# A change to a kernel

A Trainium2 kernel in raw Bass. Each change is traced through the code before it is run; then its result is given, and at the end why.

## The inputs

From the reference program:

~~~python
kernel_name = 'mk_gnn_resnorm_d2_gnn_r8_0d7f06'
~~~

The reference program's inputs, by name, type and shape:

~~~text
x: float32 [12500, 128]
src: int32 [212500]
dst: int32 [212500]
edge_attr_128: float32 [212500, 128]
L0_gnn_WQ: float32 [128, 128]
L0_gnn_WK: float32 [128, 128]
L0_gnn_WV: float32 [128, 128]
L0_gnn_WE: float32 [128, 128]
L0_gnn_bn_gamma: float32 [128]
L0_gnn_bn_beta: float32 [128]
L1_gnn_W: float32 [128, 128]
L1_gnn_att_src: float32 [128]
L1_gnn_att_dst: float32 [128]
L1_gnn_bias_gat: float32 [128]
L1_gnn_W1: float32 [128, 128]
L1_gnn_b1: float32 [128]
L1_gnn_g1: float32 [128]
L1_gnn_be1: float32 [128]
L1_gnn_W2: float32 [128, 128]
L1_gnn_b2: float32 [128]
L1_gnn_g2: float32 [128]
L1_gnn_be2: float32 [128]
~~~

## The kernel

This version passes the check below. Parts that the changes do not touch are left out, as marked.

~~~python
from contextlib import ExitStack
import concourse.bass as bass
from concourse import mybir
F32 = mybir.dt.float32
I32 = mybir.dt.int32
ALU = mybir.AluOpType
ACT = mybir.ActivationFunctionType
AX = mybir.AxisListType.X
P = 128
D = 128
H = 8
DH = D // H
# ... lines 13 to 18 left out
CE = 512
K = CE // P
U, V = 8, 16
B = 8
STAGES = 3
NC = -(-(-(-E // CE)) // V) * V
# ... lines 25 to 29 left out
LAST = E - (NC - 1) * CE
# ... lines 31 to 37 left out
LEAD = 2
# ... lines 39 to 41 left out
ROW0 = 2 * D + H
# ... lines 43 to 48 left out
    def __init__(self, eng, sem, start=0):
        self.eng, self.sem, self.start, self.n = eng, sem, start, 0
# ... lines 51 to 56 left out
def lead(eng, sems, by):
    for sem in sems:
        eng.sem_inc(sem, by)
# ... lines 60 to 108 left out
def row(ap, i):
    entry = ap[bass.ds(i, 1)]
    return entry.rearrange("a p k d -> p (a k) d") if len(ap.shape) == 4 else entry.rearrange("a p k -> p (a k)")
def before(i, slot, each, slots):
    return (i - slot) * (each // slots)
def landed(i, slot, each, slots):
    return before(i, slot, each, slots) + each
def build(nc, xt, xk, src_cols, dst_rows, dst_cols, edges, weights, vectors, out):
    with ExitStack() as ctx:
        def sb(name, shape, dt=F32):
            return ctx.enter_context(nc.sbuf_tensor(name, shape, dt))
        def dram(name, shape, dt=F32):
            return nc.dram_tensor(name, shape, dt, kind="Internal").ap()
        m = {}
        m["q_table"] = dram("q_table", [NP, D])
        m["kv_table"] = dram("kv_table", [NP, 2 * D])
        m["xl_table"] = dram("xl_table", [NP, ROW1])
        m["ad_row"] = dram("ad_row", [NP])
        m["x1t_table"] = dram("x1t_table", [P, NP])
        m["den_rows"] = dram("den_rows", [H, NP])
        m["inv_rows"] = dram("inv_rows", [H, NP])
        m["den_row1"] = dram("den_row1", [NP])
        m["inv_row1"] = dram("inv_row1", [NP])
        m["local_table"] = dram("local_table", [NC, CE])
        m["base_table"] = dram("base_table", [NC], I32)
        m["far_table"] = dram("far_table", [NC], I32)
        m["acc"] = sb("acc", [P, 2, NP])
        m["dst_local"] = sb("dst_local", [P, NC, K])
        m["base_row"] = sb("base_row", [P, NC + 1], I32)
        m["w"] = sb("w", [P, 7, D])
        m["vec"] = sb("vec", [P, 11])
        m["ident"] = sb("ident", [P, P])
        m["iota"] = sb("iota", [P, W])
        m["shifts"] = sb("shifts", [P, SHIFTS])
        m["used"] = []
        m["passed"] = ctx.enter_context(nc.semaphore("passed"))
        m["rows_in"] = [ctx.enter_context(nc.semaphore(f"rows_in{i}")) for i in range(V)]
        m["power"] = sb("power", [P, T])
        edges0(nc, m, xk, src_cols, dst_rows, dst_cols, edges, weights, vectors)
        far_windows0(nc, m, src_cols, edges)
        m["third"] = sb("third", [P, NP])
        nodes0(nc, m, xt)
        edges1(nc, m, src_cols)
        far_windows1(nc, m, src_cols)
        nodes1(nc, m, out)
def edges0(nc, m, xk, src_cols, dst_rows, dst_cols, edges, weights, vectors):
    with ExitStack() as ctx:
        sem = lambda name: counted(nc, ctx, m, name)
        sb = lambda name, shape, dt=F32: ctx.enter_context(nc.sbuf_tensor(name, shape, dt))
        ps = lambda name, shape: ctx.enter_context(nc.psum_tensor(name, shape, F32))
        acc = m["acc"]
        weights_in, rows_in, cols_in = sem("weights_in"), sem("rows_in"), sem("cols_in")
        xk_in = [sem(f"xk_in{piece}") for piece in range(len(XK_PIECES))]
        base_ready, base_stored, base_back = sem("base_ready"), sem("base_stored"), sem("base_back")
        ident_zero, made, step, scratch_free = sem("ident_zero"), sem("made"), sem("pro_step"), sem("scratch_free")
        projected, taken = sem("projected"), sem("taken")
        kv_stored = [sem(f"kv_stored{s}") for s in range(STAGES)]
        q_stored = [sem(f"q_stored{s}") for s in range(2)]
        rows = acc[0:CR, 0, 0:CJ * CE].rearrange("p (j e) -> p j e", e=CE)
        low = acc[0:CR, 0, CJ * CE:2 * CJ * CE].rearrange("p (j e) -> p j e", e=CE)
        rows_i = acc[0:CR, 0, 2 * CJ * CE:3 * CJ * CE].bitcast(I32).rearrange("p (j e) -> p j e", e=CE)
        cols_i = acc[:, 0, 3 * CJ * CE:3 * CJ * CE + NC * K].bitcast(I32).rearrange("p (c k) -> p c k", k=K)
        nodes_x = acc[:, 1, :].rearrange("p (g k q) -> p g k q", k=T, q=P)
        base_f = sb("base_f", [P, CJ])
        base_i = sb("base_i", [P, CJ], I32)
        far_f = sb("far_f", [P, CJ])
        far_i = sb("far_i", [P, CJ], I32)
        base_all_i = sb("base_all_i", [P, NC], I32)
        base_all = sb("base_all", [P, NC])
        far_row = sb("far_row", [P, NC + 1])
        kv_out = sb("kv_out", [P, STAGES, T, 2 * D])
        q_out = sb("q_out", [P, 2, T, D])
        kv_rows = m["kv_table"].rearrange("(g p k) d -> g p (k d)", k=T, p=P)
        q_rows = m["q_table"].rearrange("(g p k) d -> g p (k d)", k=T, p=P)
        src_in = [sem(f"src_in{i}") for i in range(2)]
        edge_in = [sem(f"edge_in{u}") for u in range(4)]
        window_in = [sem(f"window_in{u}") for u in range(4)]
        kv_in = m["rows_in"][0:U]
        local_in = [sem(f"local_in{u}") for u in range(4)]
        local_ready, local_stored, line_made = sem("local_ready"), sem("local_stored"), sem("line_made")
# ... lines 189 to 195 stand in the diff
        qw = sb("qw", [W, 4, D])
        local = sb("local", [W, 4, CE])
        line = sb("line", [P, 1])
        kv = sb("kv_g", [P, U, K, ROW0])
        hot = sb("hot", [P, 4, K, W])
        hott = sb("hott", [W, 2, CE])
        prod = sb("prod", [P, CE])
        score = sb("score", [P, 2, K * H])
        sums = sb("sums", [W, 2, D + H])
        ps_pair = ps("ps_pair", [P, 2, 2, CE])
# ... lines 206 to 212 stand in the diff
        @block.sync
        def _(sp):
            sp.dma_start(rows_i, dst_rows.rearrange("(p j) e -> p j e", j=CJ)).then_inc(rows_in, 16)
            sp.dma_start(cols_i, dst_cols).then_inc(cols_in, 16)
            def load_src(first, i):
                sp.dma_start(idx[:, i], src_cols[:, bass.ds(first, B * K)]).then_inc(src_in[i], 16)
            def load_edges(c, u):
                sp.dma_start(eat[:, u % 4], edges[bass.ds(c, 1)].rearrange("a d e -> d (a e)")).then_inc(edge_in[u % 4], 16)
            bases = base_registers(sp, regs, V, "sp0_base")
            def load_window(u, j):
                base = known_base(nc, sp, bases[j])
                sp.dma_start(qw[:, u % 4], m["q_table"][bass.ds(base, W), :]).then_inc(window_in[u % 4], 16)
            def load_local(c, u):
                sp.dma_start(local[:, u % 4], m["local_table"][bass.ds(c, 1), :].partition_broadcast(W)).then_inc(local_in[u % 4], 16)
            load_src(0, 0)
            load_src(B * K, 1)
            sp.wait_ge(base_ready, 1)
            sp.dma_start(m["base_table"].rearrange("(p j) -> p j", j=CJ), base_i[0:CR, :]).then_inc(base_stored, 16)
            sp.dma_start(m["far_table"].rearrange("(p j) -> p j", j=CJ), far_i[0:CR, :]).then_inc(base_stored, 16)
            def store_kv(g):
                sp.wait_ge(taken, 2 * g + 2)
                sp.dma_start(kv_rows[g], kv_out[:, g % STAGES].rearrange("p k d -> p (k d)")).then_inc(kv_stored[g % STAGES], 16)
            sp.wait_ge(local_ready, 1)
            sp.dma_start(m["local_table"].rearrange("(p j) e -> p j e", j=CJ), low).then_inc(local_stored, 16)
            for g in range(6):
                store_kv(g)
            sp.wait_ge(base_stored, 32)
            sp.dma_start(m["base_row"][0:1, 0:NC], m["base_table"].unsqueeze(0)).then_inc(base_back, 16)
            sp.dma_start(m["base_row"][FAR_ROW:FAR_ROW + 1, 0:NC], m["far_table"].unsqueeze(0)).then_inc(base_back, 16)
            sp.dma_start(base_all_i[:], m["base_table"].partition_broadcast(P)).then_inc(base_back, 16)
            for g in range(6, NG):
                store_kv(g)
            sp.wait_ge(local_stored, 16)
            for u in range(4):
                load_local(u, u)
                load_edges(u, u)
            for g in range(NG):
                sp.wait_ge(taken, 2 * NG + g + 1)
                sp.dma_start(q_rows[g], q_out[:, g % 2].rearrange("p k d -> p (k d)")).then_inc(q_stored[g % 2], 16)
            sp.wait_ge(base_back, 48)
            for s in range(2):
                sp.wait_ge(q_stored[s], 16 * ((NG + 1 - s) // 2))
            load_bases(sp, m, bases[0:4], 0)
            for u in range(4):
                load_window(u, u)
            def body(c, v, peeled):
                if v == 0:
                    load_bases(sp, m, bases[0:V - 4] if peeled else bases, c + 4)
                sp.wait_ge(spread, c + 1 + LEAD)
                if not (peeled and c + 4 >= NC):
                    load_local(c + 4, v)
                    load_edges(c + 4, v)
                    load_window(v, v)
                if v % B == 5 and not (peeled and c + 11 >= NC):
                    sp.wait_ge(kv_in[7], landed(c, v % U, 16 * K, U))
                    load_src((c - v) * K + (v // B + 2) * (B * K), v // B)
            over_chunks(sp, body, NC, V)
        @block.gpsimd
        def _(pool):
            nc.gpsimd.memset(m["ident"][:], 0.0).then_inc(ident_zero, 1)
            pool.wait_ge(ident_zero, 1)
            nc.gpsimd.affine_select(out=m["ident"][:], in_=m["ident"][:], compare_op=ALU.not_equal, fill=1.0,
                                    base=0, pattern=[[-1, P]], channel_multiplier=1).then_inc(made, 1)
            nc.gpsimd.iota(m["iota"][:], pattern=[[1, W]], base=0, channel_multiplier=0,
                           allow_small_or_imprecise_dtypes=True).then_inc(made, 1)
            nc.gpsimd.iota(m["shifts"][:], pattern=[[W, SHIFTS]], base=0, channel_multiplier=0,
                           allow_small_or_imprecise_dtypes=True).then_inc(made, 1)
            nc.gpsimd.memset(m["power"][:], -0.5).then_inc(made, 1)
            nc.gpsimd.iota(line[:], pattern=[[0, 1]], base=0, channel_multiplier=1,
                           allow_small_or_imprecise_dtypes=True).then_inc(made, 1)
            pool.wait_ge(scratch_free, 1)
            pool.wait_ge(local_stored, 16)
            nc.gpsimd.memset(acc[:, 0], 0.0).then_inc(clear, 1)
            def gather(c, v, last=False):
                u, i = v % U, v // B
                if u == 0:
                    pool.wait_ge(src_in[i], landed(c, v, 16, V))
                alone(pool, m["passed"])
                for k in range(-(-LAST // P) if last else K):
                    nc.gpsimd.indirect_dma_start(
                        out=kv[:, u, k, 0:2 * D], out_offset=None, in_=m["kv_table"],
                        in_offset=bass.IndirectOffsetOnAxis(ap=idx[:, i, u * K + k:u * K + k + 1],
                                                            axis=0)).then_inc(kv_in[u], 16)
            for s in range(STAGES):
                pool.wait_ge(kv_stored[s], 16 * (-(-(NG - s) // STAGES)))
            for u in range(U):
                gather(u, u)
            def body(c, v, peeled):
                pool.wait_ge(summed, c + 1 + LEAD)
                gather(c + U, (v + U) % V, peeled and c + U == NC - 1)
            over_chunks(pool, body, NC - U, V)
            pool.wait_ge(made, 5)
            pool.wait_ge(clear, 1)
        @block.tensor
        def _(pe):
            lead(pe, [spread, summed, turned], LEAD)
            wkv = m["w"][:, WK:WV + 1, :].rearrange("p a d -> p (a d)")
            pe.wait_ge(weights_in, 32)
            for g in range(NG):
                for piece, (first, end) in enumerate(XK_PIECES):
                    if g == first:
                        pe.wait_ge(xk_in[piece], 16)
                if g >= 2:
                    pe.wait_ge(taken, 2 * g - 2)
                for k in range(T):
                    mm = nc.tensor.matmul(ps_pair[:, g % 2, k // 2, at(k % 2, 2 * D)], nodes_x[:, g, k], wkv, start=True, stop=True)
                    if k % 2 == 1:
                        mm.then_inc(projected, 1)
            for g in range(NG):
                pe.wait_ge(taken, 2 * NG - 2 + g // 2 * 2 if g < 4 else 2 * NG + g - 3)
                for k in range(T):
                    mm = nc.tensor.matmul(ps_pair[:, 1 - g % 4 // 2, g % 2, at(k, D)], nodes_x[:, g, k], m["w"][:, WQ], start=True, stop=True)
                mm.then_inc(projected, 1)
            pe.wait_ge(made, 5)
            pe.wait_ge(taken, 3 * NG)
            def spread_out(c, u, first=False):
                b = u % 2
                pe.wait_ge(edge_in[u % 4], landed(c, u % 4, 16, 4))
                if not first:
                    pe.wait_ge(gated, c - 1 + LEAD)
                for k in range(K):
                    nc.tensor.matmul(ps_eh[:, b, k], eat[:, u % 4, at(k, P)], m["w"][:, WE], start=True, stop=True)
                pe.wait_ge(window_in[u % 4], landed(c, u % 4, 16, 4))
                pe.wait_ge(hott_ready, c + 1)
                for k in range(K):
                    mm = nc.tensor.matmul(ps_q[:, b, k], hott[:, b, at(k, P)], qw[:, u % 4], start=True, stop=True)
                mm.then_inc(spread, 1)
            def sum_up(c, u):
# ... lines 341 to 346 stand in the diff
                                          start=(k == 0), stop=(k == K - 1))
                mm.then_inc(summed, 1)
            def turn_sums(c, u):
                b = u % 2
                pe.wait_ge(sums_out, c + 1 + LEAD)
                pe.wait_ge(added, c - 1 + LEAD)
                alone(pe, m["passed"])
                nc.tensor.matmul(ps_turn[:, b, 0:W], sums[:, b, 0:D], m["ident"][0:W, 0:W], start=True, stop=True)
                nc.tensor.matmul(ps_turn[0:H, b, W:2 * W], sums[:, b, D:D + H], m["ident"][0:W, 0:W],
                                 start=True, stop=True).then_inc(turned, 1)
            spread_out(0, 0, True)
            spread_out(1, 1, True)
            def body(c, u, peeled):
                sum_up(c, u)
                if not (peeled and c + 2 >= NC):
                    spread_out(c + 2, (u + 2) % U)
                turn_sums(c, u)
            over_chunks(pe, body, NC, U)
        @block.scalar
        def _(act):
            act.dma_start(m["w"][:], weights).then_inc(weights_in, 16)
# ... lines 368 to 374 stand in the diff
                for half in range(2):
                    act.wait_ge(projected, 2 * g + half + 1)
                    nc.scalar.activation(kv_out[:, g % STAGES, 2 * half:2 * half + 2].rearrange("p k d -> p (k d)"),
                                         ps_pair[:, g % 2, half], ACT.Identity).then_inc(taken, 1)
            for g in range(NG):
                if g >= 2:
                    act.wait_ge(q_stored[g % 2], 16 * (g // 2))
                act.wait_ge(projected, 2 * NG + g + 1)
                nc.scalar.activation(q_out[:, g % 2].rearrange("p k d -> p (k d)"), ps_pair[:, 1 - g % 4 // 2, g % 2],
                                     ACT.Identity, scale=DH ** -0.5).then_inc(taken, 1)
            def keep_sums(c, u):
                b = u % 2
                act.wait_ge(summed, c + 1 + LEAD)
                act.wait_ge(turned, c - 1 + LEAD)
# ... lines 389 to 396 stand in the diff
                if not (peeled and c + 1 >= NC):
                    weigh(c + 1, (u + 1) % U)
            over_chunks(act, body, NC, U)
        @block.vector
        def _(dve):
            do = Steps(dve, step).ordered
            dve.wait_ge(rows_in, 16)
            do(nc.vector.tensor_copy(rows, rows_i))
            do(nc.vector.tensor_scalar(low, rows, 0.0, FAR, ALU.is_lt, ALU.mult))
            do(nc.vector.tensor_tensor(low, low, rows, ALU.add))
            do(nc.vector.tensor_reduce(base_f[0:CR, :], low, AX, ALU.min))
            do(nc.vector.tensor_reduce(far_f[0:CR, :], rows, AX, ALU.max))
            do(nc.vector.tensor_copy(base_i[0:CR, :], base_f[0:CR, :]))
            do(nc.vector.tensor_tensor(far_f[0:CR, :], far_f[0:CR, :], base_f[0:CR, :], ALU.subtract))
            nc.vector.tensor_copy(far_i[0:CR, :], far_f[0:CR, :]).then_inc(base_ready, 1)
            dve.wait_ge(base_ready, 1)
            nc.vector.tensor_tensor(low, rows, base_f[0:CR, :].unsqueeze(2).to_broadcast([CR, CJ, CE]),
                                    ALU.subtract).then_inc(local_ready, 1)
            dve.wait_ge(cols_in, 16)
            do(nc.vector.tensor_copy(m["dst_local"][:], cols_i))
            dve.sem_inc(scratch_free, 1)
            dve.wait_ge(base_back, 48)
            do(nc.vector.tensor_copy(base_all[:], base_all_i[:]))
            do(nc.vector.tensor_tensor(m["dst_local"][:], m["dst_local"][:],
                                       base_all[:].unsqueeze(2).to_broadcast([P, NC, K]), ALU.subtract))
            reach = far_row[FAR_ROW:FAR_ROW + 1]
            do(nc.vector.tensor_copy(reach[:, 0:NC], m["base_row"][FAR_ROW:FAR_ROW + 1, 0:NC]))
            do(nc.vector.tensor_reduce(reach[:, NC:NC + 1], reach[:, 0:NC], AX, ALU.max))
            do(nc.vector.tensor_copy(m["base_row"][FAR_ROW:FAR_ROW + 1, NC:NC + 1], reach[:, NC:NC + 1]))
            dve.wait_ge(made, 5)
            do(nc.vector.memset(ps_turn[:, :, 0:2 * W], 0.0))
            do(nc.vector.tensor_copy(ps_iota, m["iota"][:]))
            lead(dve, [gated, added], LEAD)
            def one_hot(c, u):
                nc.vector.tensor_tensor(hot[:, u % 4],
                                        m["dst_local"][:, bass.ds(c, 1), :].rearrange("p a k -> p (a k)")
                                        .unsqueeze(2).to_broadcast([P, K, W]),
                                        ps_iota.unsqueeze(1).to_broadcast([P, K, W]),
                                        ALU.is_equal).then_inc(hot_ready, 1)
            def one_hot_turned(c, u):
                dve.wait_ge(local_in[u % 4], landed(c, u % 4, 16, 4))
                nc.vector.tensor_scalar(hott[:, u % 2], local[:, u % 4], line[0:W], None, ALU.is_equal).then_inc(hott_ready, 1)
            def attend(c, u):
                b = u % 2
                short = 16 * (K - -(-LAST // P)) if isinstance(c, int) and c == NC - 1 else 0
                flat = lambda v: v.rearrange("p k d -> p (k d)")
                dve.wait_ge(spread, c + 1 + LEAD)
                dve.wait_ge(kv_in[u], landed(c, u, 16 * K, U) - short)
                nc.vector.tensor_tensor(prod[:].rearrange("p (k d) -> p k d", d=D), ps_q[:, b],
                                        kv[:, u, :, 0:D], ALU.mult).then_inc(mult, 1)
# ... lines 447 to 452 stand in the diff
                nc.vector.tensor_scalar(score[:, b], score[:, b], CLIP, -CLIP, ALU.min, ALU.max).then_inc(scored, 1)
# ... lines 454 to 460 stand in the diff
                b = u % 2
                window = acc[:, 0:2, bass.ds(known_base(nc, dve, bases[u]), W)]
                dve.wait_ge(turned, c + 1 + LEAD)
                dve.wait_ge(added, c + LEAD)
                nc.vector.tensor_tensor(window, window, ps_turn[:, b, 0:2 * W].rearrange("p (a w) -> p a w", w=W),
                                        ALU.add).then_inc(added, 1)
            for c in range(3):
                one_hot(c, c)
            one_hot_turned(0, 0)
            one_hot_turned(1, 1)
            dve.wait_ge(projected, 3 * NG)
            nc.vector.memset(acc[:, 1], ATTN_EPS).then_inc(clear, 1)
            attend(0, 0)
            one_hot_turned(2, 2)
            value(0, 0)
            dve.wait_ge(clear, 2)
            def body(c, u, peeled):
                if u == 0:
                    load_bases(dve, m, bases, c)
                if not (peeled and c + 1 >= NC):
                    attend(c + 1, (u + 1) % U)
                if not (peeled and c + 3 >= NC):
                    one_hot(c + 3, (u + 3) % U)
                    one_hot_turned(c + 3, (u + 3) % U)
                if not (peeled and c + 1 >= NC):
                    value(c + 1, (u + 1) % U)
                add_up(c, u)
            over_chunks(dve, body, NC, U)
def far_windows0(nc, m, src_cols, edges):
    with ExitStack() as ctx:
        sem = lambda name: counted(nc, ctx, m, name)
        sb = lambda name, shape, dt=F32: ctx.enter_context(nc.sbuf_tensor(name, shape, dt))
        ps = lambda name, shape: ctx.enter_context(nc.psum_tensor(name, shape, F32))
        src_in, edge_in, kv_in = sem("far0_src_in"), sem("far0_edge_in"), sem("far0_kv_in")
        hot_ready, turned, copied = sem("far0_hot_ready"), sem("far0_turned"), sem("far0_copied")
        spread, scored, weighed = sem("far0_spread"), sem("far0_scored"), sem("far0_weighed")
        valued, summed, added, step = sem("far0_valued"), sem("far0_summed"), sem("far0_added"), sem("far0_step")
        idx = sb("far0_idx", [P, K], I32)
        eat = sb("far0_eat", [P, CE])
        qw = sb("far0_qw", [W, D])
        kv = sb("far0_kv", [P, K, 2 * D])
        nodes = sb("far0_nodes", [P, W])
        hot = sb("far0_hot", [P, K, W])
        hott = sb("far0_hott", [W, CE])
        prod, score, pex = sb("far0_prod", [P, K, D]), sb("far0_score", [P, K * H]), sb("far0_pex", [P, K, H])
        ps_hott = ps("far0_ps_hott", [P, CE])
        ps_eh, ps_q, ps_sum = ps("far0_ps_eh", [P, K, D]), ps("far0_ps_q", [P, K, D]), ps("far0_ps_sum", [P, CE])
        block = ctx.enter_context(nc.Block())
        @block.sync
        def _(sp):
            def body(c, j, visit):
                sp.dma_start(idx[:], src_cols[:, at(c, K)]).then_inc(src_in, 16)
                base = window_base(nc, sp, m, c, j)
                sp.dma_start(qw[:], m["q_table"][bass.ds(base, W), :]).then_inc(edge_in, 16)
                sp.dma_start(eat[:], edges[bass.ds(c, 1)].rearrange("a d e -> d (a e)")).then_inc(edge_in, 16)
                sp.wait_ge(added, visit * 2)
            over_far_windows(sp, m, body)
        @block.gpsimd
        def _(pool):
            def body(c, j, visit):
                pool.wait_ge(src_in, visit * 16)
                alone(pool, m["passed"])
                for k in range(K):
                    nc.gpsimd.indirect_dma_start(
                        out=kv[:, k], out_offset=None, in_=m["kv_table"],
                        in_offset=bass.IndirectOffsetOnAxis(ap=idx[:, k:k + 1], axis=0)).then_inc(kv_in, 16)
            over_far_windows(pool, m, body)
        @block.tensor
        def _(pe):
            def body(c, j, visit):
                pe.wait_ge(edge_in, visit * 32)
                pe.wait_ge(hot_ready, visit)
                alone(pe, m["passed"])
                for k in range(K):
                    mm = nc.tensor.transpose(ps_hott[0:W, at(k, P)], hot[:, k], m["ident"][:])
                mm.then_inc(turned, 1)
                pe.wait_ge(copied, visit)
                alone(pe, m["passed"])
                for k in range(K):
                    nc.tensor.matmul(ps_q[:, k], hott[:, at(k, P)], qw[:], start=True, stop=True)
# ... lines 541 to 543 left out
                pe.wait_ge(valued, visit)
                alone(pe, m["passed"])
                for k in range(K):
                    nc.tensor.matmul(ps_sum[:, 0:W], kv[:, k, D:2 * D], hot[:, k], start=(k == 0), stop=(k == K - 1))
                for k in range(K):
                    mm = nc.tensor.matmul(ps_sum[0:H, W:2 * W], pex[:, k], hot[:, k], start=(k == 0), stop=(k == K - 1))
                mm.then_inc(summed, 1)
            over_far_windows(pe, m, body)
        @block.scalar
        def _(act):
            def body(c, j, visit):
# ... lines 555 to 557 left out
                nc.scalar.activation(pex[:].rearrange("p k h -> p (k h)"), score[:], ACT.Exp).then_inc(weighed, 1)
            over_far_windows(act, m, body)
        @block.vector
        def _(dve):
            dve.sem_inc(step, 4)
            def body(c, j, visit):
                do = Steps(dve, step, visit * 4).ordered
                do(nc.vector.tensor_tensor(nodes[:], m["iota"][:], m["shifts"][:, bass.ds(j, 1)].to_broadcast([P, W]),
                                           ALU.add))
                nc.vector.tensor_tensor(hot[:], m["dst_local"][:, bass.ds(c, 1), :].rearrange("p a k -> p (a k)")
                                        .unsqueeze(2).to_broadcast([P, K, W]),
                                        nodes[:].unsqueeze(1).to_broadcast([P, K, W]),
# ... lines 570 to 572 left out
                do(nc.vector.tensor_tensor(prod[:], ps_q[:], kv[:, :, 0:D], ALU.mult))
                do(nc.vector.tensor_tensor(prod[:], prod[:], ps_eh[:], ALU.mult))
                do(nc.vector.tensor_reduce(score[:], prod[:].rearrange("p k (h d) -> p (k h) d", d=DH), AX, ALU.add))
                nc.vector.tensor_scalar(score[:], score[:], CLIP, -CLIP, ALU.min, ALU.max).then_inc(scored, 1)
                dve.wait_ge(weighed, visit)
                values = kv[:, :, D:2 * D].rearrange("p k (h d) -> p k h d", d=DH)
                nc.vector.tensor_tensor(values, values, pex[:].unsqueeze(3).to_broadcast([P, K, H, DH]),
                                        ALU.mult).then_inc(valued, 1)
                base = window_base(nc, dve, m, c, j)
                window, weights = m["acc"][:, 0, bass.ds(base, W)], m["acc"][0:H, 1, bass.ds(base, W)]
                dve.wait_ge(summed, visit)
                nc.vector.tensor_tensor(weights, weights, ps_sum[0:H, W:2 * W], ALU.add).then_inc(added, 1)
                nc.vector.tensor_tensor(window, window, ps_sum[:, 0:W], ALU.add).then_inc(added, 1)
                dve.wait_ge(added, visit * 2)
# ... lines 587 to 602 left out
def nodes0(nc, m, xt):
    with ExitStack() as ctx:
        sem = lambda name: counted(nc, ctx, m, name)
        sb = lambda name, shape, dt=F32: ctx.enter_context(nc.sbuf_tensor(name, shape, dt))
        ps = lambda name, shape: ctx.enter_context(nc.psum_tensor(name, shape, F32))
# ... lines 608 to 639 left out
        ps_y = ps("ps_y", [P, 2, T, D])
        ps_x1t = ps("ps_x1t", [P, G])
        ps_xl = ps("ps_xl", [P, T, 2 * D])
        ps_xlt = ps("ps_xlt", [P, G])
        ps_logit = ps("ps_logit", [P, G])
        ps_ad = ps("ps_ad", [P, G])
        table = m["xl_table"].rearrange("(g k p) d -> g p k d", k=T, p=P)
        block = ctx.enter_context(nc.Block())
        den = sb("den0", [P, H * NP // P])
        def inverse_back(eng, heads):
            for piece, (first, end) in enumerate(PIECES):
                for h in heads:
                    eng.dma_start(acc[h * DH:(h + 1) * DH, 1, first * G:end * G],
                                  m["inv_rows"][h, first * G:end * G].partition_broadcast(DH)).then_inc(inv_in[piece], 16)
        @block.sync
        def _(sp):
            sp.dma_start(m["den_rows"], acc[0:H, 1, :]).then_inc(den_out, 16)
# ... lines 657 to 659 left out
            sp.dma_start(den[:], m["den_rows"].rearrange("h (a n) -> (h a) n", a=P // H)).then_inc(den_in, 16)
            sp.wait_ge(inverted, 1)
            sp.dma_start(m["inv_rows"].rearrange("h (a n) -> (h a) n", a=P // H), den[:]).then_inc(inv_out, 16)
            sp.wait_ge(inv_out, 16)
            inverse_back(sp, range(0, H, 2))
            lead(sp, [*x1t_out, *row_out], DMA_LEAD)
            def body(g, s):
# ... lines 667 to 670 left out
                sp.dma_start(m["ad_row"][at(g, G)].unsqueeze(0), ad[:, s]).then_inc(row_out[s], 16)
# ... lines 672 to 692 left out
        def _(pe):
            lead(pe, [x1_turned], LEAD)
# ... lines 695 to 730 left out
        def _(act):
            lead(act, [row_ready], LEAD)
            act.wait_ge(inv_out, 16)
            inverse_back(act, range(1, H, 2))
# ... lines 735 to 769 left out
        def _(dve):
            lead(dve, [taken, y_ready, kept], LEAD)
# ... lines 772 to 780 left out
            for piece, (first, end) in enumerate(PIECES):
                dve.wait_ge(inv_in[piece], 16 * H)
# ... lines 783 to 800 left out
            do(nc.vector.tensor_tensor(wa_both[:], wa[:, 0:1].to_broadcast([P, P]), wa[:, 1:2].to_broadcast([P, P]), ALU.add))
# ... lines 802 to 837 left out
def edges1(nc, m, src_cols):
    with ExitStack() as ctx:
        sem = lambda name: ctx.enter_context(nc.semaphore(name))
        sb = lambda name, shape, dt=F32: ctx.enter_context(nc.sbuf_tensor(name, shape, dt))
        ps = lambda name, shape: ctx.enter_context(nc.psum_tensor(name, shape, F32))
# ... lines 843 to 849 left out
        weighed, summed, rescaled, added, set_up = sem("weighed1"), sem("summed1"), sem("rescaled"), sem("added1"), sem("set_up")
# ... lines 851 to 863 left out
        ps_lg = ps("ps_lg", [P, 4, G])
        lg, fade = ps_lg[:, :, 0:K * W].rearrange("p b (k w) -> p b k w", w=W), ps_lg[:, :, K * W:(K + 1) * W]
        ps_tops = ps("ps_tops", [P, 2, G])
        ps_top, ps_max = ps_tops[:, :, 0:P], ps_tops[:, :, P:P + W]
        ps_sum = ps("ps_sum1", [P, 2, CE // 2])
        ps_iota = ps("ps_iota1", [P, G])[:, 0:W]
# ... lines 870 to 898 left out
        def _(pool):
# ... lines 900 to 910 left out
            def body(c, u, peeled):
                pool.wait_ge(summed, c + 1 + LEAD)
# ... lines 913 to 915 left out
        def _(pe):
            lead(pe, [summed], LEAD)
# ... lines 918 to 921 left out
            def spread_max(c, u):
                pe.wait_ge(column, c + 1)
                nc.tensor.matmul(ps_max[:, u % 2, 0:W], col[:, u % 2:u % 2 + 1].to_broadcast([W, P]),
                                 m["ident"][0:W, 0:W], start=True, stop=True).then_inc(spread, 1)
            def sum_up(c, u):
# ... lines 927 to 930 left out
                nc.tensor.matmul(ps_sum[:, b, W:2 * W], ones, pws[:, b], start=True, stop=True).then_inc(summed, 1)
# ... lines 932 to 945 left out
        def _(act):
            lead(act, [weighed], LEAD)
            bases = base_registers(act, regs, V + 2, "act1_base")
            def weigh(c, u, j, first=False):
# ... lines 950 to 952 left out
                if not first:
                    act.wait_ge(summed, c - 1 + LEAD)
                nc.scalar.copy(third[:, bass.ds(base, W)], newm[:, b]).then_inc(max_written, 1)
                nc.scalar.activation(fade[:, u % 4], drop[:, b], ACT.Exp)
                nc.scalar.activation(pw[:, b], lg[:, u % 4], ACT.Exp).then_inc(weighed, 1)
            def logits(c, u, first=False):
                if not first:
                    act.wait_ge(weighed, c - 3 + LEAD)
# ... lines 961 to 981 left out
        def _(dve):
# ... lines 983 to 985 left out
            def find_off(c, u):
# ... lines 987 to 989 left out
                nc.vector.tensor_tensor(off[:], m["dst_local"][:, bass.ds(c, 1), :].rearrange("p a k -> p (a k)")
                                        .unsqueeze(2).to_broadcast([P, K, W]),
                                        ps_iota.unsqueeze(1).to_broadcast([P, K, W]),
# ... lines 993 to 1015 left out
            def shift(c, u, running):
# ... lines 1017 to 1019 left out
                nc.vector.tensor_tensor(lg[:, u % 4], lg[:, u % 4], newm[:, b].unsqueeze(1).to_broadcast([P, K, W]),
                                        ALU.subtract).then_inc(shifted, 1)
            def sum_slots(c, u):
                dve.wait_ge(weighed, c + 1 + LEAD)
                nc.vector.tensor_reduce(pws[:, u % 2], pw[:, u % 2].rearrange("p k w -> p w k"), AX,
                                        ALU.add).then_inc(slots_summed, 1)
            def rescale(c, u, j):
                window = acc[:, 0:2, bass.ds(known_base(nc, dve, bases[j]), W)]
                dve.wait_ge(weighed, c + 1 + LEAD)
                nc.vector.tensor_tensor(window, window, fade[:, u % 4].unsqueeze(1).to_broadcast([P, 2, W]),
                                        ALU.mult).then_inc(rescaled, 1)
                return window
            def add_up(c, u, window):
                dve.wait_ge(rescaled, c + 1)
                dve.wait_ge(summed, c + 1 + LEAD)
                nc.vector.tensor_tensor(window, window, ps_sum[:, u % 2, 0:2 * W].rearrange("p (a w) -> p a w", w=W),
                                        ALU.add).then_inc(added, 1)
# ... lines 1037 to 1050 left out
            def body(c, u, peeled):
# ... lines 1052 to 1070 left out
                dve.wait_ge(added, c + 1)
            over_chunks(dve, body, NC, U)
def far_windows1(nc, m, src_cols):
    with ExitStack() as ctx:
        sem = lambda name: ctx.enter_context(nc.semaphore(name))
        sb = lambda name, shape, dt=F32: ctx.enter_context(nc.sbuf_tensor(name, shape, dt))
        ps = lambda name, shape: ctx.enter_context(nc.psum_tensor(name, shape, F32))
# ... lines 1078 to 1081 left out
        weighed, summed, added, step = sem("far1_weighed"), sem("far1_summed"), sem("far1_added"), sem("far1_step")
# ... lines 1083 to 1090 left out
        ps_top, ps_max, ps_sum = ps("far1_ps_top", [P, G]), ps("far1_ps_max", [P, G]), ps("far1_ps_sum", [P, CE])
# ... lines 1092 to 1094 left out
        def _(sp):
            def body(c, j, visit):
# ... lines 1097 to 1099 left out
                sp.wait_ge(added, visit)
# ... lines 1101 to 1112 left out
        def _(pe):
            pe.wait_ge(ones_set, 1)
            def body(c, j, visit):
# ... lines 1116 to 1119 left out
                nc.tensor.matmul(ps_max[:, 0:W], col[:].to_broadcast([W, P]), m["ident"][0:W, 0:W],
                                 start=True, stop=True).then_inc(spread, 1)
                pe.wait_ge(weighed, visit)
# ... lines 1123 to 1126 left out
                mm.then_inc(summed, 1)
            over_far_windows(pe, m, body)
        @block.scalar
        def _(act):
            def body(c, j, visit):
# ... lines 1132 to 1138 left out
                nc.scalar.activation(fade[:], drop[:], ACT.Exp)
                nc.scalar.copy(third[:, bass.ds(base, W)], newm[:])
                nc.scalar.activation(pw[:], lg[:], ACT.Exp).then_inc(weighed, 1)
            over_far_windows(act, m, body)
        @block.vector
        def _(dve):
            nc.vector.memset(ones[:], 1.0).then_inc(ones_set, 1)
            dve.sem_inc(step, 6)
            def body(c, j, visit):
                do = Steps(dve, step, visit * 6).ordered
                do(nc.vector.tensor_tensor(nodes[:], m["iota"][:], m["shifts"][:, bass.ds(j, 1)].to_broadcast([P, W]),
                                           ALU.add))
                do(nc.vector.tensor_tensor(off[:], m["dst_local"][:, bass.ds(c, 1), :].rearrange("p a k -> p (a k)")
                                           .unsqueeze(2).to_broadcast([P, K, W]),
                                           nodes[:].unsqueeze(1).to_broadcast([P, K, W]), ALU.not_equal))
# ... lines 1154 to 1164 left out
                nc.vector.tensor_tensor(lg[:], lg[:], newm[:].unsqueeze(1).to_broadcast([P, K, W]),
                                        ALU.subtract).then_inc(shifted, 1)
                window = acc[:, 0:2, bass.ds(base, W)]
                dve.wait_ge(weighed, visit)
                do(nc.vector.tensor_tensor(window, window, fade[:].unsqueeze(1).to_broadcast([P, 2, W]), ALU.mult))
                dve.wait_ge(summed, visit)
                nc.vector.tensor_tensor(window, window, ps_sum[:, 0:2 * W].rearrange("p (a w) -> p a w", w=W),
                                        ALU.add).then_inc(added, 1)
                dve.wait_ge(added, visit)
            over_far_windows(dve, m, body)
def nodes1(nc, m, out):
    with ExitStack() as ctx:
        sem = lambda name: ctx.enter_context(nc.semaphore(name))
        sb = lambda name, shape, dt=F32: ctx.enter_context(nc.sbuf_tensor(name, shape, dt))
        ps = lambda name, shape: ctx.enter_context(nc.psum_tensor(name, shape, F32))
# ... lines 1180 to 1207 left out
        ps_lin = ps("ps_lin", [P, 2, 512])
        ps_y = ps("ps_y1", [P, 2, T, D])
# ... lines 1210 to 1212 left out
        def _(sp):
            lead(sp, [*out_stored], DMA_LEAD)
            sp.dma_start(m["den_row1"].unsqueeze(0), acc[0:1, 1, :]).then_inc(den_out, 16)
# ... lines 1216 to 1249 left out
        def _(pe):
            lead(pe, [*lin, y_turned], LEAD)
# ... lines 1252 to 1271 left out
        def _(act):
            lead(act, [lin_out[0], normed], LEAD)
# ... lines 1274 to 1307 left out
        def _(dve):
            lead(dve, [y_ready, lin_out[1]], LEAD)
# ... lines 1310 to 1382 left out
def kernel(**inputs):
# ... lines 1384 to 1387 left out
    dst = np.pad(np.asarray(inputs["dst"]), (0, NC * CE - E), constant_values=-1)
    x = np.pad(np.asarray(inputs["x"]), ((0, NP - N), (0, 0)))
    arrays = {
        "xt": np.ascontiguousarray(x.T),
        "xk": np.ascontiguousarray(x.reshape(NG, P, T, D).transpose(3, 0, 2, 1)).reshape(P, NP),
        "src_cols": np.ascontiguousarray(np.pad(src, (0, NC * CE - E)).reshape(NC, K, P).transpose(2, 0, 1)).reshape(P, NC * K),
        "dst_rows": dst.reshape(NC, CE),
        "dst_cols": np.ascontiguousarray(dst.reshape(NC, K, P).transpose(2, 0, 1)),
        "edges": np.ascontiguousarray(np.pad(np.asarray(inputs["edge_attr_128"]), ((0, NC * CE - E), (0, 0)))
                                      .reshape(NC, CE, D).transpose(0, 2, 1)),
        "weights": np.ascontiguousarray(np.stack([np.asarray(inputs[n]) for n in _WEIGHTS], axis=1)),
# ... lines 1399 to 1407 left out
~~~

## The check

Each version is built for the chip and then run in the instruction-level simulator with its race detector on. The run must end, and the outputs must be finite and agree with the reference within bounds. A version can fail by a data race, a semaphore race, a deadlock, NaN or inf, wrong values, a read of memory that it has not written, or a refusal by the build. The simulator fills memory that was never written with NaN and refuses most reads of bytes that still belong to an earlier tile.

## Change 1, to the kernel above

~~~diff
--- before.py
+++ after.py
@@ -189,7 +189,7 @@
         hot_ready, hott_ready = sem("hot_ready"), sem("hott_ready")
         sums_out, turned = sem("sums_out"), sem("sums_turned")
         spread, gated, scored = sem("spread"), sem("gated"), sem("scored")
-        weighed, valued, summed, added = sem("weighed"), sem("valued"), sem("summed"), sem("added")
+        weighed, weights_kept, valued, summed, added = sem("weighed"), sem("weights_kept"), sem("valued"), sem("summed"), sem("added")
         mult, clear = sem("mult"), sem("cleared")
         idx = sb("idx", [P, 2, B * K], I32)
         eat = sb("eat", [P, 4, CE])
@@ -206,7 +206,8 @@
         ps_eh = ps_pair[:, 0].rearrange("p b (k d) -> p b k d", d=D)
         ps_q = ps_pair[:, 1].rearrange("p b (k d) -> p b k d", d=D)
         ps_sum = ps("ps_sum", [P, 2, CE // 2])
-        ps_turn = ps("ps_turn", [P, 2, CE])
+        ps_turn = ps("ps_turn", [P, 2, CE // 2])
+        ps_weight = ps("ps_weight", [P, 2, CE // 2])[:, :, 0:K * H]
         ps_iota = ps("ps_iota", [P, CE])[:, 0:W]
         regs = ctx.enter_context(ExitStack())
         block = ctx.enter_context(nc.Block())
@@ -341,6 +342,7 @@
                 b = u % 2
                 pe.wait_ge(hot_ready, c + 1)
                 pe.wait_ge(valued, c + 1)
+                pe.wait_ge(weights_kept, c + 1 + LEAD)
                 pe.wait_ge(sums_out, c - 1 + LEAD)
                 for k in range(K):
                     mm = nc.tensor.matmul(ps_sum[0:W, b, 0:D + H], hot[:, u % 4, k], kv[:, u, k, D:ROW0],
@@ -368,7 +370,7 @@
             for piece, (first, end) in enumerate(XK_PIECES):
                 act.dma_start(acc[:, 1, first * G:end * G], xk[:, first * G:end * G]).then_inc(xk_in[piece], 16)
             act.dma_start(m["vec"][:], vectors).then_inc(weights_in, 16)
-            lead(act, [sums_out], LEAD)
+            lead(act, [sums_out, weights_kept], LEAD)
             for g in range(NG):
                 if g >= STAGES:
                     act.wait_ge(kv_stored[g % STAGES], 16 * (g // STAGES))
@@ -389,8 +391,9 @@
                 nc.scalar.copy(sums[:, b], ps_sum[0:W, b, 0:D + H]).then_inc(sums_out, 1)
             def weigh(c, u):
                 act.wait_ge(scored, c + 1)
+                nc.scalar.activation(ps_weight[:, u % 2], score[:, u % 2], ACT.Exp).then_inc(weighed, 1)
                 nc.scalar.activation(kv[:, u, :, 2 * D:ROW0], score[:, u % 2].rearrange("p (k h) -> p k h", h=H),
-                                     ACT.Exp).then_inc(weighed, 1)
+                                     ACT.Exp).then_inc(weights_kept, 1)
             weigh(0, 0)
             def body(c, u, peeled):
                 keep_sums(c, u)
@@ -447,6 +450,7 @@
                 dve.wait_ge(mult, c * 2 + 1)
                 nc.vector.tensor_tensor(prod[:], prod[:], flat(ps_eh[:, b]), ALU.mult).then_inc(gated, 1)
                 dve.wait_ge(gated, c + 1 + LEAD)
+                dve.wait_ge(weights_kept, c - 1 + LEAD)
                 nc.vector.tensor_reduce(score[:, b], prod[:].rearrange("p (h d) -> p h d", d=DH), AX,
                                         ALU.add).then_inc(mult, 1)
                 dve.wait_ge(mult, c * 2 + 2)
@@ -454,7 +458,8 @@
             def value(c, u):
                 dve.wait_ge(weighed, c + 1)
                 values = kv[:, u, :, D:2 * D].rearrange("p k (h d) -> p k h d", d=DH)
-                nc.vector.tensor_tensor(values, values, kv[:, u, :, 2 * D:ROW0].unsqueeze(3).to_broadcast([P, K, H, DH]),
+                weights = ps_weight[:, u % 2].rearrange("p (k h) -> p k h", h=H)
+                nc.vector.tensor_tensor(values, values, weights.unsqueeze(3).to_broadcast([P, K, H, DH]),
                                         ALU.mult).then_inc(valued, 1)
             bases = base_registers(dve, regs, U, "dve0_base")
             def add_up(c, u):
~~~

### Trace

1. The hunks, in order.
- Hunk 1: a new semaphore `weights_kept`.
- Hunk 2: `ps_turn` shrinks from `[P, 2, CE]` to `[P, 2, CE // 2]`; a new `ps_weight` of `[P, 2, CE // 2]`, viewed as `[:, :, 0:K * H]`.
- Hunk 3: `sum_up` on TensorE gains `pe.wait_ge(weights_kept, c + 1 + LEAD)`.
- Hunk 4: ScalarE leads `weights_kept` by `LEAD`.
- Hunk 5: `weigh` writes the exponentials twice: into `ps_weight[:, u % 2]` (increments `weighed`), then into `kv[:, u, :, 2 * D:ROW0]` (increments `weights_kept`).
- Hunk 6: `attend` gains `dve.wait_ge(weights_kept, c - 1 + LEAD)` before it overwrites `score[:, b]`.
- Hunk 7: `value` reads its weights from `ps_weight[:, u % 2]` in place of `kv`.

2. PSUM space. A bank is 2 KiB per partition, and there are 8. Before: `ps_pair` is 2·2·512·4 = 8192 B, `ps_sum` 2·256·4 = 2048 B, `ps_turn` 4096 B, `ps_iota` 2048 B, in all 16384 B. After: 8192 + 2048 + 2048 (`ps_turn`) + 2048 (`ps_weight`) + 2048 = 16384 B, exactly 8 banks. It fits. Each of `ps_turn` and `ps_weight` now holds slot 0 at bytes 0 to 1023 and slot 1 at bytes 1024 to 2047 of a single bank.

3. Bounds and legality. `ps_turn[:, b, 0:2 * W]` needs 2W ≤ 256. The definition of `W` is left out. The printed `ps_sum[0:W, ...]` and `m["ident"][0:W, 0:W]` bound W by 128, so 2W ≤ 256 holds. `K * H` = 4·8 = 32 columns, equal to the width of `score[:, u % 2]`. ScalarE writes fp32 to PSUM, which is legal. The multiply in `value` has one SBUF input (`values`) and one PSUM input (`weights`), within the limit of one PSUM tensor input. All matmuls into `ps_turn` carry `start=True, stop=True`, so the second one clearing the bank's bits harms no accumulation.

4. Counts of `weights_kept`. It starts at 2 and gains one per `weigh`; after `weigh(c)` it reads 2 + c + 1. `sum_up(0)` waits for 3, which means `weigh(0)`'s write into `kv` is complete; `sum_up(5)` waits for 8, `weigh(5)`; `sum_up(NC - 1)` waits for NC + 2, the final value. `attend(0)` waits for 1 and `attend(1)` for 2, both met by the lead; `attend(2)` waits for 3, so `weigh(0)` has finished reading `score[:, 0]` before the reduce overwrites it. Only ScalarE increments it, and the Trainium skill (PSUM — Partial Sum Buffer) gives that engine's queue as strict FIFO. No cycle: `weigh(c)` needs `scored` ≥ c + 1 from `attend(c)`, which needs only `weigh(c - 2)`.

5. First write and reuse of `ps_weight`. Is a slot read before it is written? `value(c)` waits `weighed` ≥ c + 1, incremented by the activation that writes slot `c % 2`. Is slot 0 overwritten by `weigh(2)` while `value(0)` reads it? `weigh(2)` waits `scored` ≥ 3, from `attend(2)` in trip 1 of VectorE, many VectorE instructions after `value(0)`. A semaphore chain also exists: `attend(2)` waits `spread` ≥ 5, from `spread_out(2)`, issued after `sum_up(0)`, which waits `valued` ≥ 1. The address hazard is closed by `pe.wait_ge(valued, c + 1)`.

6. The bank of `ps_weight`. Can ScalarE write slot `(c + 1) % 2` while VectorE reads slot `c % 2`? `weigh(1)` waits `scored` ≥ 2, from `attend(1)` in trip 0. `attend(1)` waits `spread` ≥ 4, from `spread_out(1)`, which is issued before any `sum_up`, so that chain does not cover `value(0)`. Two other links do. VectorE issues `value(0, 0)` before `attend(1)` on its FIFO queue. ScalarE runs `keep_sums(0)` before `weigh(1)`, with `act.wait_ge(summed, c + 1 + LEAD)` = 3, and `sum_up(0)` waited `valued` ≥ 1. In general `weigh(c + 1)` follows `keep_sums(c)`, `sum_up(c)`, `value(c)`. In the other direction `value(c + 1)` waits for `weigh(c + 1)`'s PSUM write. Accesses to this bank alternate strictly.

7. The second activation and `kv`. It writes columns 256 to 263 of `kv[:, u]` while `value` may be rewriting columns 128 to 255: disjoint SBUF bytes. The gather writes `0:2 * D` only. The previous reader of those columns, `sum_up(c - 8)`, precedes `keep_sums(c - 1)`. The two activations write different memories and only read `score`. Clean.

8. The bank of `ps_turn`, old layout. Slot 0 filled one bank and slot 1 the next. The waits were written for that: `turn_sums(c)` has `pe.wait_ge(sums_out, c + 1 + LEAD)` and `pe.wait_ge(added, c - 1 + LEAD)`; `add_up(c)` has `dve.wait_ge(turned, c + 1 + LEAD)`. `added` starts at 2 and reads 2 + c + 1 after `add_up(c)`.

9. The same waits in the new layout. `turn_sums(0)` waits `added` ≥ 1, met by the lead, and writes bytes from 0 on. `add_up(0)` waits `turned` ≥ 3 and reads slot 0 on all 128 partitions. `turn_sums(1)` waits `added` ≥ 2, again met by the lead, and writes slot 1, from byte 1024 of the same bank, on all 128 partitions. Does anything else order `add_up(0)` before `turn_sums(1)`?
- `sum_up(1)` waits `valued` ≥ 2. VectorE's trip 0 runs `attend(1)`, `one_hot(3)`, `one_hot_turned(3)`, `value(1)`, then `add_up(0)`. So `valued` = 2 is raised just before `add_up(0)` and says nothing about it.
- `sums_out` ≥ 4 comes from `keep_sums(1)`, which waits `summed` ≥ 4 and `turned` ≥ 2; neither depends on `add_up(0)`.
- `spread_out(3)` waits `gated` ≥ 4, from `attend(1)`, and `hott_ready` ≥ 4, from `one_hot_turned(3)`; both precede `add_up(0)`. Its DMA waits come from SyncE, which waits on `spread` and `kv_in` only.
- `alone(pe, m["passed"])`: its body is left out; the printed `add_up` increments only `added`.

No printed line orders the pair. For c = 5: `turn_sums(5)` waits `added` ≥ 6, which is `add_up(3)`, while `add_up(4)` remains free to read slot 0. The last trip, `turn_sums(NC - 1)` against `add_up(NC - 2)`, is the same.

10. A possible objection: `ps_sum` also keeps two slots in one bank. There the accesses alternate. `keep_sums(c)` waits for `sum_up(c)`; `sum_up(c + 1)` waits `valued` ≥ c + 2, from `value(c + 1)`, after `weigh(c + 1)`, which ScalarE issues after `keep_sums(c)`, and now also waits `weights_kept` directly. `ps_turn` has no chain of that kind, as step 9 shows.

11. Consequence. The Trainium skill (PSUM — Partial Sum Buffer) states that a TensorE write and a VectorE read in the same bank and quadrant collide even at different columns, and that the guard must be by bank, not by address. `turn_sums(c + 1)` writes and `add_up(c)` reads the one bank on all four quadrants, unordered.

12. Weighing. Space, operand legality, the `weights_kept` counts and the `ps_weight` bank all close. The one open fault is the shared bank of `ps_turn`. In time `add_up(0)` will usually finish first, since TensorE still has `sum_up(1)` and `spread_out(3)` to run, so values could stay right; but the missing order holds on every schedule and on every trip from c = 1. Some doubt remains over how the detector treats disjoint columns of a bank and over the unseen `alone`. The forecast is a data race, a PSUM bank conflict between `add_up(0)` and `turn_sums(1)`.

Verdict before the run: it fails with a data race (chance of passing: 25 in 100).

### Result

The version failed with a data race.

~~~text
PsumBankConflict: PSUM bank conflict (core 0): PE WRITE(ps_turn) and the earlier DVE READ(ps_turn) both use PSUM bank 5, partitions 0-31, and nothing orders them: the earlier instruction is DVE instruction #37 and engine PE is only synchronized with DVE instructions through #36.
Prior Instruction I-2566 : DVE TensorTensor out=[dt.float32@acc_set:R[DVE_tmp_2569][[25600, 128], [12800, 2], [1, 64]]] in=[dt.float32@acc_set:R[DVE_tmp_2569][[25600, 128], [12800, 2], [1, 64]], dt.float32@ps_turn_set:[[512, 128], [1, 128]]] op=AluOpType.add  update:S[added]++1
Current Instruction I-1762 :  PE Matmult out=[dt.float32@ps_turn_set+256:[[512, 128], [1, 64]]] in=[dt.float32@ident_set:[[128, 64], [1, 64]], dt.float32@sums_set+136:[[272, 64], [1, 128]]] start_tensor_calc=True stop_tensor_calc=True tile_size=(64, 128) tile_position=(0, 0) 
~~~

## Trying a fix

Step 9 found it. Bank 5 is the halved `ps_turn`; DVE #37 is `add_up(0)`, reading slot 0; the PE write at `+256` from `sums_set+136` is `turn_sums(1)`, slot 1. `turn_sums(c)` must wait for `add_up(c - 1)`; restoring two banks would need nine.

~~~diff
--- before.py
+++ after.py
@@ -352,5 +352,5 @@
                 b = u % 2
                 pe.wait_ge(sums_out, c + 1 + LEAD)
-                pe.wait_ge(added, c - 1 + LEAD)
+                pe.wait_ge(added, c + LEAD)
                 alone(pe, m["passed"])
                 nc.tensor.matmul(ps_turn[:, b, 0:W], sums[:, b, 0:D], m["ident"][0:W, 0:W], start=True, stop=True)
~~~

`added` reads c + 2 once `add_up(c - 1)` completes, so `turn_sums(c)` then writes a bank nobody reads; the lead meets c = 0. Deadlock is the new risk: `add_up(c - 1)` follows `attend(c)` and `value(c)`, which need `spread_out(c)` and `weigh(c)`, hence `sum_up(c - 1)`, all issued before this wait. No cycle appears and PSUM stays at eight banks. `ps_weight` and `ps_sum` alternate; left-out lines leave a small doubt. Chance of passing: 91 in 100.

The patched version passed the check.

The patched version passed, in the simulator and not on a chip. The run confirms that the new wait orders the shared `ps_turn` bank without a deadlock; the rest of the change, `ps_weight` and the `weights_kept` waits, passed with it and was not tested apart. The patch cures the fault and keeps the whole change. It gives up an overlap: `turn_sums(c)` can no longer run while `add_up(c - 1)` is pending.

## Why change 1 failed

Before the change each slot of `ps_turn` filled its own bank, so waiting for `add_up(c - 2)`, the last reader of the same slot, was enough. The change put both slots into one bank and left that wait as it was, so nothing ordered `turn_sums(c)` after `add_up(c - 1)`. By the Trainium skill (PSUM — Partial Sum Buffer), two engines on one bank and quadrant must be ordered, even at disjoint columns. On a chip, by that page, an overlap raises `PSUM_COLLISION` and can give wrong reads (not run).

The trace in hindsight. Step 9 decided it; its semaphore counts recount correctly. These phrases are false, without effect on the finding. Step 9: SyncE "waits on `spread` and `kv_in` only". That holds inside the loop; the loads for `spread_out(3)` are issued before it, after waits on `taken`, `local_stored`, `base_back`, `q_stored` and others, none involving `added`. Step 4: `attend(c)` "needs only `weigh(c - 2)`"; it also waits on `spread`, `kv_in`, `mult` and `gated`.

Step 3 bounded the unprinted `W` by 128; the message shows 64. Step 9 rested on the unprinted `alone`; the first result shows that it does not order the pair. The detector does flag disjoint columns of one bank. Step 12's "will usually finish first" was a guess that no run tested. The pass of the patched version agrees with step 12 that the shared bank of `ps_turn` was the one open fault.

To carry over. When a change shrinks a double-buffered PSUM tensor so that both slots fall into one 2 KiB bank and share a quadrant, recount the writer's wait: unless another chain of waits already orders the pair, it must cover the other engine's access to the other slot from the previous trip, not only its access to the same slot two trips back.
